# A change to a kernel

A Trainium2 kernel in Tile for eight cores. Each change is traced through the code before it is run; then its result is given, and at the end why.

## The inputs

From the reference program:

~~~python
kernel_name = 'mk_adj_preln_d2_adj_512_702b9b'
_drawn_inputs = setup_float32
def setup_float32(seed: int = 0):
    np.random.seed(seed)
    _w = jnp.asarray
    def _rec_inputs():
        import jax
        import jax.numpy as jnp
        _gk = jax.random.key(0)
        x = -0.0002928 + 1 * jax.random.normal(jax.random.fold_in(_gk, 1), (4096, 512), jnp.float32)
        _w = (1.0 + jnp.arange(4096, dtype=jnp.float32)) ** -0.5
        _w = _w / _w.mean()
        _pij = jnp.clip(0.00195312 * _w[:, None] * _w[None, :], 0.0, 1.0)
        _a = jax.random.uniform(jax.random.fold_in(_gk, 2), (4096, 4096)) < _pij
        _af = _a.astype(jnp.float32)
        adj = _af
        return x, adj
    x, adj = _rec_inputs()
    def _L0_gnn_setup():
        import jax, jax.numpy as jnp
        import numpy as np
        N = 8192
        D_IN = 512
        D_OUT = 512
        NEG_BIG = -9000000000000000.0
        key = jax.random.key(0)
        kx, ka, kw, kb, kn, ke = jax.random.split(key, 6)
        x = jax.random.normal(kx, (N, D_IN), dtype=jnp.float32)
        adj = (jax.random.uniform(ka, (N, N)) > 0.9).astype(jnp.float32)
        stdv = 1.0 / np.sqrt(D_OUT)
        weight = jax.random.uniform(kw, (D_IN, D_OUT), minval=-stdv, maxval=stdv, dtype=jnp.float32)
        bias = jax.random.uniform(kb, (D_OUT,), minval=-stdv, maxval=stdv, dtype=jnp.float32)
        node_w = jax.random.uniform(kn, (D_IN, 1), minval=-1.0, maxval=1.0, dtype=jnp.float32)
        stdv_e = 1.0 / np.sqrt(D_IN)
        edge_w = jax.random.uniform(ke, (D_IN, D_IN), minval=-stdv_e, maxval=stdv_e, dtype=jnp.float32)
        return {'x': x, 'adj': adj, 'weight': weight, 'bias': bias, 'node_w': node_w, 'edge_w': edge_w}
    _L0_gnn_all = _L0_gnn_setup()
    _L0_gnn_in = {k: v for k, v in _L0_gnn_all.items() if k in ('weight', 'bias', 'node_w', 'edge_w', )}
    del _L0_gnn_all
    def _L1_gnn_setup():
        import jax, jax.numpy as jnp
        import numpy as np
        key = jax.random.key(0)
        k1, k2, k3 = jax.random.split(key, 3)
        N, D_in, D_out = (8192, 512, 512)
        features = jax.random.normal(k1, (N, D_in), dtype=jnp.float32)
        adj = jax.random.uniform(k2, (N, N), dtype=jnp.float32)
        limit = float(np.sqrt(6.0 / (D_in + D_out)))
        weight = jax.random.uniform(k3, (D_in, D_out), dtype=jnp.float32, minval=-limit, maxval=limit)
        return {'features': features, 'adj': adj, 'weight': weight}
    _L1_gnn_all = _L1_gnn_setup()
    _L1_gnn_in = {k: v for k, v in _L1_gnn_all.items() if k in ('weight', )}
    del _L1_gnn_all
    return {
        "x": x,
        "adj": adj,
        "L0_gnn_weight": _L0_gnn_in["weight"],
        "L0_gnn_bias": _L0_gnn_in["bias"],
        "L0_gnn_node_w": _L0_gnn_in["node_w"],
        "L0_gnn_edge_w": _L0_gnn_in["edge_w"],
        "L1_gnn_weight": _L1_gnn_in["weight"],
    }
def setup_float32(seed=0):
    import zlib
    import numpy as np
    out = dict(_drawn_inputs(seed))
    spreads = {}
    factors = {'L0_gnn_weight': 29.767, 'L0_gnn_node_w': 28.863, 'L0_gnn_edge_w': 35.327}
    for name, (base, spread) in spreads.items():
        noise = np.random.default_rng([zlib.crc32(name.encode()), seed]).standard_normal(out[name].shape)
        drawn = base * np.exp(spread * noise) if base else spread * noise
        out[name] = jnp.asarray(drawn.astype(out[name].dtype))
    for name, factor in factors.items():
        out[name] = (out[name] * factor).astype(out[name].dtype)
    return out
def setup_inputs():
    return {k: jnp.asarray(v).astype(jnp.bfloat16) for k, v in setup_float32(0).items()}
~~~

## The kernel

This version passes the check below.

~~~python
from contextlib import ExitStack
from concourse import mybir
from concourse.libnrt import PhysicalAddress, get_dma_mask_from_physical, logical_to_physical_core_id
BF = mybir.dt.bfloat16
F32 = mybir.dt.float32
I32 = mybir.dt.int32
ALU = mybir.AluOpType
ACT = mybir.ActivationFunctionType
AX = mybir.AxisListType
ALL = [list(range(8))]
def input_shard_spec():
    cores = ("core_a", "core_b", "hbm")
    return {"x": (cores, None), "adj": (cores, None)}
def kernel(tc, ins, outs):
    with ExitStack() as ctx:
        _kernel(ctx, tc, ins, outs[0])
def _kernel(ctx, tc, ins, out):
    nc = tc.nc
    x, adj = ins["x"], ins["adj"]
    w0, b0 = ins["L0_gnn_weight"], ins["L0_gnn_bias"]
    nw, ew, w1 = ins["L0_gnn_node_w"], ins["L0_gnn_edge_w"], ins["L1_gnn_weight"]
    big = ctx.enter_context(tc.sbuf_pool(name="big", bufs=1))
    wk = ctx.enter_context(tc.sbuf_pool(name="wk", bufs=1))
    ps = ctx.enter_context(tc.psum_pool(name="ps", bufs=1))
    ctx.enter_context(tc.manual_schedule(engines=None))
    g1 = [big.tile([128, 2, 8, 512], BF, name=f"g1_{b}") for b in range(2)]
    g2 = [big.tile([128, 8, 512], BF, name=f"g2_{t}") for t in range(4)]
    lg_all = big.tile([128, 8, 4], F32, name="lg_all")
    raw = [big.tile([128, 4, 1024], BF, name=f"raw{t}") for t in range(4)]
    mat = [big.tile([128, 16, 4, 32], F32, name=f"mat{t}") for t in range(4)]
    nat = [m[:].rearrange("p m g i -> p (m g i)").bitcast(BF).rearrange("p (g j) -> p g j", g=4) for m in mat]
    xt = [big.tile([128, 512], BF, name=f"xt{t}") for t in range(4)]
    x1s = [big.tile([128, 512], F32, name=f"x1_{t}") for t in range(4)]
    hhT = [big.tile([128, 4, 128], BF, name=f"hhT{t}") for t in range(4)]
    mks = [big.tile([128, 512], F32, name=f"mk{i}") for i in range(12)]
    nwb = big.tile([128, 512], BF, name="nwb")
    bb = big.tile([128, 512], BF, name="bb")
    idf = big.tile([128, 128], F32, name="idf")
    sel = big.tile([128, 4, 32], F32, name="sel")
    grp = big.tile([128, 4, 2], F32, name="grp")
    ones = big.tile([128, 128], F32, name="ones")
    eps = big.tile([128, 1], F32, name="eps")
    lg = big.tile([128, 4], F32, name="lg")
    att = big.tile([128, 4], F32, name="att")
    nd = big.tile([128, 64], F32, name="nd")
    rsum = [big.tile([128, 4, 2], F32, name=f"rsum{t}") for t in range(4)]
    def piece(t):
        return g1[t // 2][:, t % 2]
    def wload(w, nm, *deps):
        t = wk.tile([128, 2, 2, 512], BF, name=nm, tag="w", bufs=2)
        after(nc.sync.dma_start(out=t[:], in_=w.rearrange("(kb p e) n -> p kb e n", p=128, e=2)), *deps)
        return t
    def after(later, *insts):
        for i in insts:
            tc.add_manual_dep(later.ins, i.ins.name, mybir.DependencyInfo(
                mybir.DependencyClass.Sync, mybir.DependencyReason.DATA), reason="order of use")
        return later
    adjr = adj.rearrange("(b g i e) j -> b e i g j", g=4, i=32, e=2)
    def adj_load(t, gs, *insts):
        for g in gs:
            after(nc.sync.dma_start(out=raw[t][:, g], in_=adjr[t // 2, t % 2][:, g].rearrange("i (q j) -> q i j", q=4)),
                  *insts)
    xr = x.rearrange("(b p e) f -> b e p f", p=128, e=2)
    for t in range(4):
        nc.sync.dma_start(out=xt[t][:], in_=xr[t // 2, t % 2])
        if t == 1:
            ewt = wload(ew, "ewt")
    w0t = wload(w0, "w0t")
    adj_load(0, range(3))
    zero = mks[11]
    nc.vector.memset(zero[:, 0:256], 0.0)
    nc.vector.memset(eps[:], 1e-5)
    nc.scalar.activation(nd[:, 0:1], eps[:], ACT.Sqrt)
    nc.gpsimd.memset(idf[:], 0.0)
    nc.gpsimd.affine_select(out=idf[:], in_=idf[:], compare_op=ALU.not_equal, fill=1.0, base=0,
                            pattern=[[-1, 128]], channel_multiplier=1)
    nc.gpsimd.memset(ones[:], 1.0)
    nc.vector.tensor_reduce(sel[:, 0], idf[:].rearrange("p (q i) -> p i q", q=4), AX.X, ALU.add)
    for q in range(1, 4):
        nc.vector.tensor_copy(sel[:, q], sel[:, 0])
    for b in range(2):
        nc.vector.tensor_reduce(grp[:, :, b], idf[:].rearrange("p (q i) -> p q i", q=4), AX.X, ALU.add)
    warm = ps.tile([128, 512], F32, name="warm", tag="acc", bufs=3)
    for i in range(9):
        nc.tensor.matmul(warm[:], zero[:].bitcast(BF)[:, 0:128], zero[:].bitcast(BF)[:, 0:512], start=True, stop=True)
    def stats(src):
        st = wk.tile([128, 6], F32, name="st", tag="st", bufs=4)
        mv = wk.tile([128, 2], F32, name="mv", tag="mv", bufs=6)
        rs = wk.tile([128, 2], F32, name="rs", tag="rs", bufs=6)
        nc.vector.bn_stats(st[:], src)
        nc.vector.bn_aggr(mv[:], st[:])
        nc.scalar.activation(rs[:, 1:2], mv[:, 1:2], ACT.Sqrt, bias=eps[:], scale=1.0)
        return mv, rs
    def stats_act(src):
        mv = wk.tile([128, 2], F32, name="mv", tag="mv", bufs=6)
        rs = wk.tile([128, 2], F32, name="rs", tag="rs", bufs=6)
        nc.scalar.activation(mks[10][:], src, ACT.Copy, scale=1.0 / 512, accum_out=mv[:, 0:1])
        yield mv, rs
        nc.vector.tensor_scalar(rs[:, 0:1], mv[:, 0:1], -1.0, None, ALU.mult)
        nc.scalar.activation(mks[10][:], src, ACT.Square, bias=rs[:, 0:1], scale=1.0, accum_out=mv[:, 1:2])
        nc.scalar.activation(rs[:, 1:2], mv[:, 1:2], ACT.Sqrt, bias=eps[:], scale=1.0 / 512)
    def normed(src, mv, rs):
        nc.vector.reciprocal(rs[:, 0:1], rs[:, 1:2])
        n = wk.tile([128, 512], BF, name="n", tag="n", bufs=2)
        nc.vector.tensor_scalar(n[:], src, mv[:, 0:1], rs[:, 0:1], ALU.subtract, ALU.mult)
        return n
    def transposed(n):
        pt = ps.tile([128, 2, 128], F32, name="pt", tag="tr", bufs=2)
        for kb in range(2):
            nc.tensor.transpose(pt[:, kb], n[:].bitcast(F32)[:, kb * 128:(kb + 1) * 128], idf[:])
        return pt
    def relu_of(pt):
        hT = wk.tile([128, 512], BF, name="hT", tag="hT", bufs=4)
        nc.vector.tensor_scalar(hT[:], pt[:].rearrange("p a b -> p (a b)").bitcast(BF), 0.0, None, ALU.max)
        return hT[:].rearrange("p (kb i e) -> p kb i e", e=2, kb=2)
    def rows_matmul(hT, w):
        pm = ps.tile([128, 512], F32, name="pm", tag="s", bufs=3)
        for k in range(4):
            nc.tensor.matmul(pm[:], hT[:, k // 2, :, k % 2], w[:, k // 2, k % 2], start=(k == 0), stop=(k == 3))
        o = wk.tile([128, 512], BF, name="o", tag="o", bufs=4)
        return o, nc.scalar.activation(o[:], pm[:], ACT.Copy)
    def send(c, dst, src, sem):
        inc = c.remote_dma_broadcast_einops(dst, src, remote_sem=sem, repeat="R p f -> S p R f")
        c.wait_inc(sem, inc, acquire=[dst])
    def send_chunks(c, dst, src, sem):
        inc = c.remote_dma_broadcast_einops(dst, src, remote_sem=sem, repeat="R (s u) f -> S (R u) s f",
                                            sizes={"u": 16})
        c.wait_inc(sem, inc, acquire=[dst])
    def mask(t, g):
        nc.vector.tensor_scalar(nat[t][:, g], raw[t][:, g], 0.0, -9e15, ALU.is_le, ALU.mult)
    def blocks(ap):
        return ap.bitcast(F32).rearrange("p (r m u) -> p m r u", r=2, u=16)
    def adj_transpose(t, gs=range(4)):
        for g in gs:
            nc.vector.transpose(mat[t][:, :, g], blocks(raw[t][:, g]))
    masked, cmax, mx, nmx = {}, {}, {}, {}
    def slot(t, g, b):
        if t < 2:
            return ((0, 4), (8, 12))[t][b] + g
        return ((0, 4), (8, 0))[t - 2][g // 2] + g % 2 * 2 + b
    def natural(ap, b):
        return ap.rearrange("p (r b f) -> p b r f", r=2, b=2)[:, b]
    def score(t, g, b):
        if t not in cmax:
            cmax[t] = wk.tile([128, 4, 2], F32, name="cmax", tag="cmax", bufs=2)
        k = slot(t, g, b)
        mk = masked[t, g, b] = mks[k][:] if k < 12 else more[k - 12]
        pm = ps.tile([128, 2, 2, 128], F32, name="pm", tag="s", bufs=3)
        for k in range(4):
            for q in range(4):
                nc.tensor.matmul(pm[q * 32:(q + 1) * 32], hhT[t][:, k, g * 32:(g + 1) * 32],
                                 g1[b][:, :, 2 * q:2 * q + 2, k * 128:(k + 1) * 128], start=(k == 0), stop=(k == 3))
        nc.vector.tensor_tensor_reduce(
            mk.rearrange("p (r j e) -> p r j e", r=2, e=2), pm[:].rearrange("p e r j -> p r j e"),
            natural(nat[t][:, g], b).rearrange("p r (j e) -> p r j e", e=2),
            1.0, -3.0e38, ALU.add, ALU.max, cmax[t][:, g, b:b + 1])
    def row_max(t):
        m = wk.tile([128, 4], F32, name="mx", tag="mx", bufs=2)
        nc.vector.tensor_reduce(m[:], cmax[t][:], AX.X, ALU.max, negate=True)
        mx[t] = wk.tile([32, 4, 4], F32, name="mq", tag="mq", bufs=2)
        for q in range(4):
            nc.scalar.activation(mx[t][:, q], m[q * 32:(q + 1) * 32], ACT.Copy)
    def exps(t):
        m = wk.tile([32, 4], F32, name="mr", tag="mr", bufs=2)
        nc.vector.tensor_reduce(m[:], mx[t][:].rearrange("p q g -> p g q"), AX.X, ALU.min)
        nmx[t] = wk.tile([128, 4], F32, name="nmx", tag="nmx", bufs=2)
        for q in range(4):
            nc.scalar.activation(nmx[t][q * 32:(q + 1) * 32], m[:], ACT.Copy)
        for u in range(8):
            b, g = (u // 4, u % 4) if t < 2 else (u % 2, u // 2)
            nc.scalar.activation(natural(nat[t][:, g], b), masked[t, g, b].rearrange("p (r f) -> p r f", r=2),
                                 ACT.Exp, bias=nmx[t][:, g:g + 1], scale=1.0, accum_out=rsum[t][:, g, b:b + 1])
    PT = {}
    accs = {}
    def att_mult(t, gs=range(4)):
        for g in gs:
            nc.gpsimd.tensor_tensor(nat[t][:, g], nat[t][:, g], raw[t][:, g], ALU.mult)
    def att_transpose(t, gs=range(4)):
        if t not in PT:
            PT[t] = wk.tile([128, 16, 4, 32], F32, name="PT", tag="PT", bufs=2)
        for g in gs:
            nc.vector.transpose(PT[t][:, :, g], blocks(nat[t][:, g]))
    def lhs(T, m, e):
        return T[:].bitcast(BF).rearrange("p m g (i e) -> p m e g i", e=2)[:, m, e]
    def attend(t, b, ss=range(8)):
        if b == 0 and ss[0] == 0:
            accs[t] = ps.tile([128, 512], F32, name="acc", tag="acc", bufs=3)
        for s in ss:
            for e in range(2):
                nc.tensor.matmul(accs[t][:], lhs(PT[t], b * 8 + s, e), g2[2 * b + e][:, s],
                                 start=(b == 0 and s == 0 and e == 0), stop=(b == 1 and s == 7 and e == 1))
    lgf = lg_all[:].rearrange("p a b -> p (a b)")
    def node_rows():
        nc.vector.tensor_reduce(nd[:, 4:5], lgf, AX.X, ALU.max)
    def node_max():
        p1 = ps.tile([128, 256], F32, name="p1", tag="tr", bufs=2)
        nc.tensor.transpose(p1[0:1, 0:128], nd[:, 4:5], idf[:])
        nc.vector.tensor_reduce(nd[0:1, 0:1], p1[0:1, 0:128], AX.X, ALU.max, negate=True)
    def node_exp():
        p2 = ps.tile([128, 256], F32, name="p2", tag="tr", bufs=2)
        nc.tensor.matmul(p2[:, 0:1], ones[0:1, :], nd[0:1, 0:1], start=True, stop=True)
        nc.vector.tensor_copy(nd[:, 1:2], p2[:, 0:1])
        nc.scalar.activation(nd[:, 16:48], lgf, ACT.Exp, bias=nd[:, 1:2], scale=1.0, accum_out=nd[:, 2:3])
        nc.scalar.activation(nd[:, 8:12], lg[:], ACT.Exp, bias=nd[:, 1:2], scale=1.0)
    def node_sum():
        p3 = ps.tile([128, 256], F32, name="p3", tag="tr", bufs=2)
        nc.tensor.matmul(p3[:, 0:1], ones[:], nd[:, 2:3], start=True, stop=True)
        nc.vector.reciprocal(nd[:, 3:4], p3[:, 0:1])
        nc.vector.tensor_scalar(att[:], nd[:, 8:12], nd[:, 3:4], None, ALU.mult)
    scl = {}
    def scales(t):
        p4 = ps.tile([128, 2, 128], F32, name="p4", tag="tr", bufs=2)
        nc.tensor.matmul(p4[:, 0, 0:8], sel[:].rearrange("p q i -> p (q i)"), rsum[t][:].rearrange("p g b -> p (g b)"),
                         start=True, stop=True)
        w = wk.tile([128, 12], F32, name="sc", tag="sc", bufs=4)
        nc.vector.tensor_tensor_reduce(w[:, 0:8], p4[:, 0, 0:8], grp[:].rearrange("p g b -> p (g b)"), 1.0, 0.0,
                                       ALU.mult, ALU.add, w[:, 8:9])
        nc.vector.reciprocal(w[:, 9:10], w[:, 8:9])
        nc.vector.tensor_tensor(w[:, 10:11], w[:, 9:10], att[:, t:t + 1], ALU.mult)
        scl[t] = w[:, 10:11]
    h2n, h2T = {}, {}
    st = {}
    def close0(t):
        nc.vector.scalar_tensor_tensor(x1s[t][:], accs[t][:], scl[t], x1s[t][:], ALU.mult, ALU.add)
    def close0_norm(t):
        st[t] = stats(x1s[t][:])
    def close0_normed(t):
        h2n[t] = normed(x1s[t][:], *st[t])
    def close0_transpose(t):
        h2T[t] = relu_of(transposed(h2n[t]))
    def close0_send(t):
        o, _ = rows_matmul(h2T[t], w1t)
        send_chunks(c, piece(t), o[:], c.sems[t])
    def layer1(t, pcs, first, last, tag="acc", cols=slice(0, 512)):
        if first:
            accs[t, cols.start] = ps.tile([128, 512], F32, name="acc", tag=tag, bufs=3)
        acc = accs[t, cols.start][:, 0:cols.stop - cols.start]
        todo = [(pc, s) for pc in pcs for s in range(8)]
        for i, (pc, s) in enumerate(todo):
            nc.tensor.matmul(acc, lhs(mat[t], pc // 2 * 8 + s, pc % 2), piece(pc)[:, s, cols],
                             start=(first and i == 0), stop=(last and i == len(todo) - 1))
    outr = out.rearrange("(c b p e) f -> b e p c f", p=128, e=2, c=8)
    def to_rank0(c, dst, src, sem):
        for arm in tc.SwitchCoreId([mybir.EngineType.Pool], n=128):
            rank = arm.logical % 8
            cores = [logical_to_physical_core_id(arm.logical - rank + r) for r in range(8)]
            to0 = [get_dma_mask_from_physical(k, cores[0]) for k in cores]
            there = PhysicalAddress.from_phys(cores[0])
            c.remote_dma(dst[:, rank], src, remote_sem=sem, dma_engine_mask=to0[rank],
                         pid=there.pnc, routing_id=there.rid)
            if rank == 0:
                c.wait_inc(sem, sum(m.bit_count() for m in to0), acquire=[dst])
    def close1(t, sem, cols=slice(0, 512)):
        n = cols.stop - cols.start
        o = wk.tile([128, 512], BF, name="o", tag="o", bufs=4)
        nc.vector.scalar_tensor_tensor(o[:, 0:n], accs[t, cols.start][:, 0:n], 0.0, x1s[t][:, cols], ALU.max, ALU.add)
        to_rank0(c, g2[t][:, :, cols], o[:, 0:n], sem)
        nc.sync.dma_start(out=outr[t // 2, t % 2][:, :, cols], in_=g2[t][:, :, cols])
    cc = tc.collective(replica_groups=ALL, shared_outs=[g[:] for g in g1 + g2] + [lg_all[:]], sems=9)
    c = cc.__enter__()
    s1 = c.sems
    hTs, ev, sev, sup = [], [], [], []
    def head(t):
        pm = ps.tile([128, 4, 128], F32, name="pm", tag="s", bufs=3)
        for kc in range(4):
            for k in range(4):
                nc.tensor.matmul(pm[:, kc], ewt[:, k // 2, k % 2, kc * 128:(kc + 1) * 128],
                                 hTs[t][:, k // 2, :, k % 2], start=(k == 0), stop=(k == 3))
        ev.append(nc.scalar.activation(hhT[t][:], pm[:], ACT.Copy))
        send(c, piece(t), hhT[t][:].rearrange("p a b -> p (a b)"), s1[t])
    def support(t):
        o, e = rows_matmul(hTs[t], w0t)
        sev.append(e)
        sup.append(o)
    ns, pts = {}, {}
    def normed_transposed(t):
        ns[t] = normed(xt[t][:], *st[t])
        pts[t] = transposed(ns[t])
    on_act = stats_act(xt[1][:])
    st[1] = next(on_act)
    st[0] = stats(xt[0][:])
    next(on_act, None)
    normed_transposed(0)
    normed_transposed(1)
    hTs.append(relu_of(pts[0]))
    hTs.append(relu_of(pts[1]))
    head(0)
    st[2] = stats(xt[2][:])
    head(1)
    support(0)
    normed_transposed(2)
    st[3] = stats(xt[3][:])
    hTs.append(relu_of(pts[2]))
    head(2)
    normed_transposed(3)
    support(1)
    hTs.append(relu_of(pts[3]))
    head(3)
    support(2)
    support(3)
    for t in range(4):
        send_chunks(c, g2[t][:], sup[t][:], s1[4 + t])
    adj_load(0, range(3, 4), ev[1])
    adj_load(1, range(4), ev[1])
    nbs, st0 = [], dict(st)
    for t in range(4):
        mv, rs = st[t]
        nbs.append(wk.tile([128, 1], F32, name="nb", tag="nb", bufs=4))
        nc.vector.scalar_tensor_tensor(nbs[t][:], mv[:, 0:1], -1.0, rs[:, 0:1], ALU.mult, ALU.mult)
    for g in range(4):
        mask(0, g)
    nc.scalar.activation(nd[:, 0:1], eps[:], ACT.Exp)
    after(nc.sync.dma_start(out=nwb[:], in_=nw[:, :].rearrange("k o -> (o k)").unsqueeze(0).to_broadcast([128, 512])),
          ev[3])
    adj_load(2, range(4), ev[3])
    adj_load(3, range(4), sev[3])
    after(nc.sync.dma_start(out=bb[:], in_=b0[:].unsqueeze(0).to_broadcast([128, 512])), sev[3])
    w1t = wload(w1, "w1t", sev[3])
    def logit_rows(t):
        nc.scalar.activation(x1s[t][:], xt[t][:], ACT.Relu, bias=nbs[t][:], scale=st0[t][1][:, 0:1])
    def logits(t):
        nc.vector.tensor_tensor_reduce(x1s[t][:], x1s[t][:], nwb[:], 1.0, 0.0, ALU.mult, ALU.add, lg[:, t:t + 1])
    def bias_rows(t):
        nc.gpsimd.tensor_tensor(x1s[t][:], xt[t][:], bb[:], ALU.add)
    spare = wk.tile([128, 16, 4, 32], F32, name="PT", tag="PT", bufs=2)
    more = [spare[:].rearrange("p m g i -> p (m g i)")[:, k * 512:(k + 1) * 512] for k in range(4)]
    for g in range(4):
        score(0, g, 0)
    for g in range(4):
        mask(1, g)
        score(1, g, 0)
    for t in range(4):
        logit_rows(t)
    for g in range(4):
        score(0, g, 1)
    row_max(0)
    logits(0)
    exps(0)
    for g in range(4):
        score(1, g, 1)
        if g < 3:
            logits(g + 1)
    row_max(1)
    send(c, lg_all[:], lg[:], s1[8])
    cc.__exit__(None, None, None)
    att_mult(0)
    for g in range(4):
        mask(2, g)
        score(2, g, 0)
        if g == 1:
            exps(1)
            att_mult(1)
        score(2, g, 1)
        if g >= 2:
            att_transpose(0, range(g - 2, g - 1))
    row_max(2)
    for g in range(4):
        mask(3, g)
        score(3, g, 0)
        if g == 3:
            node_max()
        score(3, g, 1)
        if g == 0:
            exps(2)
            att_mult(2, range(0, 2))
        if g < 2:
            att_transpose(0, range(g + 2, g + 3))
        if g == 2:
            node_rows()
    row_max(3)
    node_exp()
    cc = tc.collective(replica_groups=ALL, shared_outs=[g[:] for g in g1], sems=4)
    c = cc.__enter__()
    att_transpose(1, range(0, 2))
    exps(3)
    att_mult(2, range(2, 4))
    for t in range(2):
        bias_rows(t)
    att_mult(3)
    for t in range(2, 4):
        bias_rows(t)
    att_transpose(1, range(2, 4))
    attend(0, 0)
    node_sum()
    attend(0, 1)
    scales(0)
    close0(0)
    close0_norm(0)
    att_transpose(2)
    attend(1, 0)
    close0_normed(0)
    attend(1, 1, range(0, 3))
    close0_transpose(0)
    attend(1, 1, range(3, 8))
    scales(1)
    close0(1)
    close0_norm(1)
    close0_send(0)
    att_transpose(3, range(0, 2))
    close0_normed(1)
    att_transpose(3, range(2, 4))
    attend(2, 0, range(0, 6))
    close0_transpose(1)
    adj_transpose(0)
    attend(2, 0, range(6, 8))
    attend(2, 1, range(0, 3))
    close0_send(1)
    scales(2)
    adj_transpose(1)
    attend(2, 1, range(3, 8))
    close0(2)
    close0_norm(2)
    close0_normed(2)
    adj_transpose(2, range(0, 2))
    attend(3, 0)
    close0_transpose(2)
    adj_transpose(2, range(2, 4))
    attend(3, 1, range(0, 3))
    close0_send(2)
    scales(3)
    attend(3, 1, range(3, 8))
    close0(3)
    close0_norm(3)
    close0_normed(3)
    adj_transpose(3, range(0, 2))
    layer1(0, (0, 1), True, False)
    close0_transpose(3)
    layer1(1, (0,), True, False)
    adj_transpose(3, range(2, 4))
    close0_send(3)
    cc.__exit__(None, None, None)
    layer1(1, (1,), False, False)
    layer1(2, (0, 1), True, False, "s")
    cc = tc.collective(replica_groups=ALL, shared_outs=[g[:] for g in g2], sems=5)
    c = cc.__enter__()
    for t in range(3):
        layer1(t, (2, 3), False, True)
        close1(t, c.sems[t])
    for hf in range(2):
        cols = slice(hf * 256, hf * 256 + 256)
        layer1(3, (0, 1, 2, 3), True, True, "s", cols)
        close1(3, c.sems[3 + hf], cols)
    cc.__exit__(None, None, None)
~~~

## The check

Each version is built for the chip and then run in the instruction-level simulator with its race detector on. The run must end, and the outputs must be finite and agree with the reference within bounds. A version can fail by a data race, a semaphore race, a deadlock, NaN or inf, wrong values, a read of memory that it has not written, or a refusal by the build. The simulator fills memory that was never written with NaN and refuses most reads of bytes that still belong to an earlier tile. Tile gives a tile its slot at its first write; tiles of one tag take their slots in the order in which the code first writes them, while other ready work may be reordered; a deadlock over slots is found when the kernel is built.

## Change 1, to the kernel above

~~~diff
--- before.py
+++ after.py
@@ -91,18 +91,20 @@
         nc.vector.bn_aggr(mv[:], st[:])
         nc.scalar.activation(rs[:, 1:2], mv[:, 1:2], ACT.Sqrt, bias=eps[:], scale=1.0)
         return mv, rs
-    def stats_act(src):
+    negated = set()
+    def stats_act(t):
         mv = wk.tile([128, 2], F32, name="mv", tag="mv", bufs=6)
         rs = wk.tile([128, 2], F32, name="rs", tag="rs", bufs=6)
-        nc.scalar.activation(mks[10][:], src, ACT.Copy, scale=1.0 / 512, accum_out=mv[:, 0:1])
+        negated.add(id(mv))
+        nc.scalar.activation(mks[8 + t][:], xt[t][:], ACT.Copy, scale=-1.0 / 512, accum_out=mv[:, 0:1])
         yield mv, rs
-        nc.vector.tensor_scalar(rs[:, 0:1], mv[:, 0:1], -1.0, None, ALU.mult)
-        nc.scalar.activation(mks[10][:], src, ACT.Square, bias=rs[:, 0:1], scale=1.0, accum_out=mv[:, 1:2])
+        nc.scalar.activation(mks[8 + t][:], xt[t][:], ACT.Square, bias=mv[:, 0:1], scale=1.0, accum_out=mv[:, 1:2])
         nc.scalar.activation(rs[:, 1:2], mv[:, 1:2], ACT.Sqrt, bias=eps[:], scale=1.0 / 512)
     def normed(src, mv, rs):
         nc.vector.reciprocal(rs[:, 0:1], rs[:, 1:2])
         n = wk.tile([128, 512], BF, name="n", tag="n", bufs=2)
-        nc.vector.tensor_scalar(n[:], src, mv[:, 0:1], rs[:, 0:1], ALU.subtract, ALU.mult)
+        nc.vector.tensor_scalar(n[:], src, mv[:, 0:1], rs[:, 0:1],
+                                ALU.add if id(mv) in negated else ALU.subtract, ALU.mult)
         return n
     def transposed(n):
         pt = ps.tile([128, 2, 128], F32, name="pt", tag="tr", bufs=2)
@@ -135,14 +137,14 @@
             nc.vector.transpose(mat[t][:, :, g], blocks(raw[t][:, g]))
     masked, cmax, mx, nmx = {}, {}, {}, {}
     def slot(t, g, b):
-        if t < 2:
-            return ((0, 4), (8, 12))[t][b] + g
-        return ((0, 4), (8, 0))[t - 2][g // 2] + g % 2 * 2 + b
+        if t < 3:
+            return ((0, 4), (8, 0), (12, 4))[t][b] + g
+        return (8, 0)[g // 2] + g % 2 * 2 + b
     def natural(ap, b):
         return ap.rearrange("p (r b f) -> p b r f", r=2, b=2)[:, b]
     def score(t, g, b):
         if t not in cmax:
-            cmax[t] = wk.tile([128, 4, 2], F32, name="cmax", tag="cmax", bufs=2)
+            cmax[t] = wk.tile([128, 4, 2], F32, name="cmax", tag="cmax", bufs=3)
         k = slot(t, g, b)
         mk = masked[t, g, b] = mks[k][:] if k < 12 else more[k - 12]
         pm = ps.tile([128, 2, 2, 128], F32, name="pm", tag="s", bufs=3)
@@ -276,20 +278,21 @@
     def normed_transposed(t):
         ns[t] = normed(xt[t][:], *st[t])
         pts[t] = transposed(ns[t])
-    on_act = stats_act(xt[1][:])
-    st[1] = next(on_act)
+    on_act = {t: stats_act(t) for t in (1, 2)}
+    st[1] = next(on_act[1])
     st[0] = stats(xt[0][:])
-    next(on_act, None)
+    next(on_act[1], None)
     normed_transposed(0)
+    st[2] = next(on_act[2])
     normed_transposed(1)
+    next(on_act[2], None)
     hTs.append(relu_of(pts[0]))
     hTs.append(relu_of(pts[1]))
     head(0)
-    st[2] = stats(xt[2][:])
+    st[3] = stats(xt[3][:])
     head(1)
+    normed_transposed(2)
     support(0)
-    normed_transposed(2)
-    st[3] = stats(xt[3][:])
     hTs.append(relu_of(pts[2]))
     head(2)
     normed_transposed(3)
@@ -306,13 +309,13 @@
     for t in range(4):
         mv, rs = st[t]
         nbs.append(wk.tile([128, 1], F32, name="nb", tag="nb", bufs=4))
-        nc.vector.scalar_tensor_tensor(nbs[t][:], mv[:, 0:1], -1.0, rs[:, 0:1], ALU.mult, ALU.mult)
+        nc.vector.scalar_tensor_tensor(nbs[t][:], mv[:, 0:1], 1.0 if id(mv) in negated else -1.0, rs[:, 0:1], ALU.mult, ALU.mult)
     for g in range(4):
         mask(0, g)
     nc.scalar.activation(nd[:, 0:1], eps[:], ACT.Exp)
+    adj_load(2, range(4), ev[1])
     after(nc.sync.dma_start(out=nwb[:], in_=nw[:, :].rearrange("k o -> (o k)").unsqueeze(0).to_broadcast([128, 512])),
           ev[3])
-    adj_load(2, range(4), ev[3])
     adj_load(3, range(4), sev[3])
     after(nc.sync.dma_start(out=bb[:], in_=b0[:].unsqueeze(0).to_broadcast([128, 512])), sev[3])
     w1t = wload(w1, "w1t", sev[3])
@@ -324,18 +327,22 @@
         nc.gpsimd.tensor_tensor(x1s[t][:], xt[t][:], bb[:], ALU.add)
     spare = wk.tile([128, 16, 4, 32], F32, name="PT", tag="PT", bufs=2)
     more = [spare[:].rearrange("p m g i -> p (m g i)")[:, k * 512:(k + 1) * 512] for k in range(4)]
+    for t in range(4):
+        logit_rows(t)
     for g in range(4):
         score(0, g, 0)
     for g in range(4):
         mask(1, g)
         score(1, g, 0)
-    for t in range(4):
-        logit_rows(t)
+    for g in range(3):
+        mask(2, g)
+        score(2, g, 0)
     for g in range(4):
         score(0, g, 1)
     row_max(0)
     logits(0)
     exps(0)
+    att_mult(0, range(0, 2))
     for g in range(4):
         score(1, g, 1)
         if g < 3:
@@ -343,16 +350,14 @@
     row_max(1)
     send(c, lg_all[:], lg[:], s1[8])
     cc.__exit__(None, None, None)
-    att_mult(0)
-    for g in range(4):
-        mask(2, g)
-        score(2, g, 0)
-        if g == 1:
+    att_mult(0, range(2, 4))
+    mask(2, 3)
+    score(2, 3, 0)
+    for g in range(4):
+        score(2, g, 1)
+        if g == 0:
             exps(1)
             att_mult(1)
-        score(2, g, 1)
-        if g >= 2:
-            att_transpose(0, range(g - 2, g - 1))
     row_max(2)
     for g in range(4):
         mask(3, g)
@@ -363,10 +368,9 @@
         if g == 0:
             exps(2)
             att_mult(2, range(0, 2))
-        if g < 2:
-            att_transpose(0, range(g + 2, g + 3))
-        if g == 2:
+        if g == 1:
             node_rows()
+        att_transpose(0, range(g, g + 1))
     row_max(3)
     node_exp()
     cc = tc.collective(replica_groups=ALL, shared_outs=[g[:] for g in g1], sems=4)
@@ -399,15 +403,15 @@
     att_transpose(3, range(0, 2))
     close0_normed(1)
     att_transpose(3, range(2, 4))
-    attend(2, 0, range(0, 6))
+    attend(2, 0)
+    attend(2, 1, range(0, 1))
     close0_transpose(1)
     adj_transpose(0)
-    attend(2, 0, range(6, 8))
-    attend(2, 1, range(0, 3))
+    attend(2, 1, range(1, 4))
     close0_send(1)
     scales(2)
     adj_transpose(1)
-    attend(2, 1, range(3, 8))
+    attend(2, 1, range(4, 8))
     close0(2)
     close0_norm(2)
     close0_normed(2)
~~~

### Trace

1. Hunks in order.
- `stats_act(t)`: scale becomes `-1.0 / 512`, Square's bias becomes `mv[:, 0:1]`, scratch becomes `mks[8 + t]`, and `id(mv)` enters `negated`. `normed` picks add or subtract.
- `slot`: new numbering over `mks` and `more`. `cmax` goes to `bufs=3`.
- Prologue: tile 2's statistics move to ScalarE and `normed_transposed(2)` precedes `support(0)`.
- `nbs` sign; `adj_load(2)` waits on `ev[1]`.
- `logit_rows` earlier; `mask`/`score(2, 0..2, 0)` earlier; `att_mult(0)` split.
- Scoring loop 2 rewritten; `att_transpose(0)` all in loop 3; `node_rows` at g==1.
- `attend(2, ...)` cut differently.

2. Sign algebra. The Copy with accumulator gives mv[:,0] = −mean. Square then computes (x − mean)², summed into mv[:,1], and Sqrt scales by 1/512. `normed` computes (x + (−mean))·rstd for ids in `negated`, which is right. `nbs` takes 1.0·(−mean)·rstd, equal to the other branch's −1.0·mean·rstd. Square reads column 0 and writes column 1 of the same tile, so no bytes overlap. The ScalarE accumulator result feeding the next ScalarE instruction's pointer operand is the pattern that the Trainium skill's VectorE page reports stale without a semaphore. Here both are traced accesses of a Tile tile, read after write, and no critical section hides them; Tile generates that wait.

3. Could `id(mv)` be reused by a later tile, giving add where subtract belongs? `close0_norm` overwrites `st[t]`, but `st0 = dict(st)` is taken before any overwrite and keeps all four first tuples referenced for the whole build. The ids of mv 1 and 2 stay taken, so layer-1 tiles get subtract.

4. Generators: `next(on_act[2])` emits the Copy and yields; `next(on_act[2], None)` emits Square and Sqrt before `normed_transposed(2)`. rs column 0 is no longer written in `stats_act`; its first writer is `reciprocal` in `normed`, ahead of `normed`'s own read, `nbs` and `logit_rows`. Bias column mv[:,0] is written by the Copy. Scratch: t=1 uses mks[9], t=2 uses mks[10]; the warm-up source is mks[11], and `score(1, ...)` overwrites them later as tracked writes.

5. Prologue slots. Tag "tr" has two: pts0, pts1, then pts2 needs `relu_of(pts[0])`, which is earlier on VectorE. Tag "n": n2 needs the transposes of n0, earlier on TensorE. ScalarE order is copy1, sqrt0, square1, sqrt1, copy2, square2, sqrt2, ev0, sqrt3, ev1. Sqrt3 needs VectorE's bn of tile 3, after relu0/relu1, which need only transposes. No cycle. `mv` and `rs` have six slots: four here, two in layer 1, and the seventh waits for readers long past. `hTs` still gets 0,1,2,3 in order.

6. Slot numbering by hand.
- t=0: b0 0–3, b1 4–7.
- t=1: b0 8–11, b1 0–3.
- t=2: b0 12–15, b1 4–7.
- t=3: g0 8,9; g1 10,11; g2 0,1; g3 2,3.

Code order: score(0,·,0) writes 0–3, score(1,·,0) 8–11, score(2,0..2,0) 12–14, score(0,·,1) 4–7. Then `exps(0)` reads 0–7. Next score(1,0,1) writes slot 0: is its old value still wanted? Its reader, exps(0) u=0, is earlier in the code, so Tile orders write after read. The last of that loop, slot 3, follows u=3. Slot 15 is fresh. score(2,0,1) writes slot 4 after exps(0) u=4. `exps(1)` reads 8–11 then 0–3, issued after score(2,0,1), before anything rewrites them. score(3,0,0) writes 8 after that; score(3,3,1) writes 3 after it too. `exps(2)` reads 12–15 and 4–7, which t=3 never touches. Every maximum's operand survives.

7. Could ScalarE and VectorE wait on each other there? score(1,0,1) on VectorE waits for exps(0) u=0, which waits for the nmx copies, then for the `mr` reduce, issued on VectorE before score(1,0,1). The `row_max(0)` copies also precede. Chain closed. For t=2, exps(1) needs row_max(1), before the loop.

8. `cmax`: tiles 0, 1 and 2 now live together, since cmax[2] is first written before `row_max(0)`. With two buffers this would stall; `bufs=3` covers it. cmax[3] takes cmax[0]'s slot, freed by row_max(0). Tags mx, mq, mr, nmx (two each) keep the order 0,1,2,3 with the same consumer separation.

9. Space in bytes per partition. Big: g1 32768, g2 32768, raw 32768, mat 32768, xt 4096, x1s 8192, hhT 4096, mks 24576 give 172032; small tiles with 32-byte padding give 4224. wk: w 8192, n 2048, hT 4096, o 4096, PT 16384 give 34816; small: st 128, mv 192, rs 192, cmax 96, mx 64, mq 128, mr 64, nmx 64, nb 128, sc 256 = 1312. Total 212384 against about 212,800 (about 208 KiB). The extra 32 bytes fits with about 400 to spare.

10. `spare` and PT. Spare's first write is now score(2,0,0), ahead of PT[0]'s at `att_transpose(0, ...)` in loop 3. PT[1] takes spare's slot at `att_transpose(1, range(0, 2))`; spare's last reader is exps(2), issued in loop 3 at g==0. PT[2] still follows attend(0). Loop 3 covers att_transpose(0) for g=0..3, all before `attend(0, 0)`.

11. Early data. mask(2,0) needs raw[2], loaded after ev[1] on the sync queue; only raw[2] is written there and nothing else held it. nwb follows, waiting for ev[3]; ScalarE reaches ev[3] without needing logits. mask(2,·) writes mat[2], previously unused. `logit_rows` needs `nbs`, issued before the masks, and writes x1s ahead of logits.

12. Pool: `att_mult(0, range(0, 2))` now sits before `send(c, lg_all...)`. It waits for exps(0), which needs g1[1] from all cores; those sends are earlier. No core's earlier sends depend on another's lg_all, so no ring forms. att_mult(0, 2:4) supplies the rest before att_transpose(0). `node_rows` at g==1 follows the lg_all send and its `acquire`, and still precedes `node_max` at g==3.

13. `attend(2)`: b0 0–7, b1 0, 1–3, 4–7; start at b0 s0 e0, stop at b1 s7 e1. The intervening transposes and matmuls use "tr" and "s" tiles, in other banks. PT[2] is complete before. All g1 score reads remain before the second collective's entry.

14. Weighing: nothing found fails. The riskiest new access is score(1,g,1) overwriting slots 0–3, closed by `exps(0)` standing before that loop with its tracked reads. What remains is the builder's handling of the early Pool work around the collective, and the thin space margin. The forecast is that the version will pass.

Verdict before the run: it passes the check (chance of passing: 88 in 100).

### Result

The version passed the check.

## Why change 1 passed

A near version deadlocked:

~~~text
concourse.bass_interp.DeadlockException: Deadlock detected!
Tile cmax_552 (needed by I-570, InstCustomDveAnt from kernel.py::155) is waiting for a slot of tag 'cmax' (without tag= or offset=, a tile's tag is its name) of pool 'wk' (bufs=2); all of that tag's slots are held by cmax_401, cmax_475.
Tile pm_609 (needed by I-610, InstMatmult from kernel.py::153) is waiting for a slot of tag 's' of pool 'ps' (bufs=3); all of that tag's slots are held by pm_553, pm_572, pm_591.
If the tiles on a line above must be live at the same time, raise bufs= for their tag or give some of them another tag.
[cut]
~~~

From that version to this one:

~~~diff
--- before.py
+++ after.py
@@ -145,5 +145,5 @@
     def score(t, g, b):
         if t not in cmax:
-            cmax[t] = wk.tile([128, 4, 2], F32, name="cmax", tag="cmax", bufs=2)
+            cmax[t] = wk.tile([128, 4, 2], F32, name="cmax", tag="cmax", bufs=3)
         k = slot(t, g, b)
         mk = masked[t, g, b] = mks[k][:] if k < 12 else more[k - 12]
~~~

The place that could most easily have broken is the first write of the third `cmax` tile. The change moves `score(2, 0..2, 0)` ahead of `score(0, g, 1)` and `row_max(0)`. Tile 2's `cmax` is therefore first written while the tiles of `t` 0 and 1 are both live. `row_max(0)`, the last reader of the first one, stands later in the code and needs four more scores of tile 0. `bufs=3` gives the third tile its own slot.

The near version has `bufs=2`, and its message shows the cycle: `cmax_552`, needed by I-570, waits while `cmax_401` and `cmax_475` hold both slots. The numbering makes `cmax_552` tile 2's. Behind it, `pm_553`, `pm_572` and `pm_591` are the three early score outputs, which their reductions on VectorE cannot release. `pm_609`, likely `score(0, 0, 1)`'s, finds no `s` slot, so `row_max(0)` never comes and `cmax_401` is never freed.

The rule, from the message: tiles of a tag that must be live together need as many `bufs`. In the kernel before the change two were enough, because `score(2, ...)` stood after `row_max(0)`. `cmax[3]` comes after `row_max(0)` and takes its slot.

On a chip. No chip run of this version is shown, and a pass in the simulator leaves that open.

The trace in hindsight. The forecast was right. Step 8 decided it: it named the three live `cmax` tiles, said "With two buffers this would stall", and the near run confirms it. It did not follow the chain on through the `s` slots. Step 9 recounts to 212384 of about 212,800 bytes, and the build's acceptance settles its fit. The pass also settles, for the simulator, the `mks` slot reuse of step 6 and the Pool order of step 12. No step rested on left-out lines.

To carry over. When a change moves a tile's first write ahead of the last reader of an earlier tile of the same tag, count how many tiles of that tag are live there and compare with `bufs`. Then check whether the delayed reader stands behind the waiting write.
